# A change to a kernel

A Trainium2 kernel in raw Bass for eight cores. Each change is traced through the code before it is run; then its result is given, and at the end why.

## The inputs

The reference program's inputs, by name, type and shape, before any split over the cores:

~~~text
L0_attn_hidden_states: float32 [4, 2048, 2048]
L0_attn_w_q: float32 [128, 2048]
L0_attn_w_k: float32 [128, 2048]
L0_attn_w_v: float32 [128, 2048]
L0_attn_w_o: float32 [2048, 128]
L0_attn_gate: float32 [1]
L0_attn_M: float32 [128, 128]
L0_attn_z: float32 [128]
L0_ffn_w_gate: float32 [8192, 2048]
L0_ffn_w_up: float32 [8192, 2048]
L0_ffn_w_down: float32 [2048, 8192]
~~~

## The kernel

This version passes the check below. Parts that the changes do not touch are left out, as marked.

~~~python
import numpy as np
import concourse.bass as bass
import concourse.mybir as mybir
from concourse.bass_utils import run_bass_kernel_spmd
from contextlib import ExitStack
F32 = mybir.dt.float32
BF16 = mybir.dt.bfloat16
F16 = mybir.dt.float16
F8 = mybir.dt.float8e4
U16 = mybir.dt.uint16
Alu = mybir.AluOpType
Act = mybir.ActivationFunctionType
Axis = mybir.AxisListType
B, S, H, D, I = 4, 2048, 2048, 128, 8192
T = 1024
HT = T // 2
NC = H // 128
NG = I // 2048
EPS_ATT = 1e-6
EPS_LN = 1e-5
# ... lines 21 to 28 left out
Y_SCALE = 2.0 ** 32
# ... lines 30 to 39 left out
UNITS = units()
NU = len(UNITS)
# ... lines 42 to 53 left out
LAST = (NG - 1) * NC * 2
DN_ALL = NG * NC * 2
def part_buffer(e):
    return e % 2 if e % (2 * NC) < 4 else e % 4
def part_uses(e, b):
    return sum(1 for k in range(e) if part_buffer(k) == b)
def slots_to_quantize(u):
    if not 0 <= u < NU:
        return []
    kind, g, t = UNITS[u]
# ... lines 64 to 68 left out
def build_program():
    nc = bass.Bass("TRN2", target_bir_lowering=False)
    xown = nc.dram_tensor("xown", [NC, 128, T], F32, kind="ExternalInput").ap()
    xprev = nc.dram_tensor("xprev", [NC, 128, T], F32, kind="ExternalInput").ap()
    wqA = nc.dram_tensor("wqA", [128, H], F32, kind="ExternalInput").ap()
    wkA = nc.dram_tensor("wkA", [128, H], F32, kind="ExternalInput").ap()
    wvA = nc.dram_tensor("wvA", [128, H], F32, kind="ExternalInput").ap()
    woA = nc.dram_tensor("woA", [128, H], F32, kind="ExternalInput").ap()
    Mm = nc.dram_tensor("Mm", [D, D], F32, kind="ExternalInput").ap()
    zv = nc.dram_tensor("zv", [D, 1], F32, kind="ExternalInput").ap()
    gate = nc.dram_tensor("gate", [128, 1], F32, kind="ExternalInput").ap()
    cflag = nc.dram_tensor("cflag", [128, 1], F32, kind="ExternalInput").ap()
    umask = nc.dram_tensor("umask", [128, 128], F32, kind="ExternalInput").ap()
    identf = nc.dram_tensor("identf", [128, 128], F32, kind="ExternalInput").ap()
    swapf = nc.dram_tensor("swapf", [128, 128], F32, kind="ExternalInput").ap()
    onesh = nc.dram_tensor("onesh", [128, 128], F32, kind="ExternalInput").ap()
# ... lines 85 to 92 stand in the diff
        XQ = sb("XQ", [128, NC * T], BF16)
        INTER = sb("INTER", [128, NC * T])
        IQ = sb("IQ", [128, NC * T], BF16)
        WST = [sb("WST0", [128, 4096]), sb("WST1", [128, 4096])]
        ABS = sb("ABS", [128, 4096], BF16)
        Y16 = sb("Y16", [128, 4096], F16)
        WQ = [sb("WQ0", [128, 4096], BF16), sb("WQ1", [128, 4096], BF16)]
        YB = sb("YB", [128, 2 * HT])
        IM = sb("IM", [128, 4 * T], BF16)
        IABS, IRUN, IEM, IINV = (IM[:, i * T:(i + 1) * T] for i in range(4))
        Q8 = sb("Q8", [128, T], F8)
        AM = [sb("AM0", [128, 256], BF16), sb("AM1", [128, 256], BF16)]
        AMX = sb("AMX", [128, 256], BF16)
        WEM = sb("WEM", [128, 256], BF16)
        WINV = sb("WINV", [128, 256], BF16)
        swapb = sb("swapb", [128, 128], BF16)
        bank = [st.enter_context(nc.psum_tensor(f"bank{i}", [128, 512], F32)) for i in range(8)]
# ... lines 110 to 115 stand in the diff
        psG = lambda n, hf: ps(4 * gu_unit(n) + 2 * hf)
        psU = lambda n, hf: ps(4 * gu_unit(n) + 2 * hf + 1)
        psD = lambda e: ps(4 * dn_unit(e) + e % 4)
        hi_of = lambda ap: ap.bitcast(BF16).rearrange("p (n two) -> p n two", two=2)[:, :, 1]
        lo16 = lambda ap: ap.bitcast(U16).rearrange("p (n two) -> p n two", two=2)[:, :, 0]
        lobf = lambda ap: ap.bitcast(BF16).rearrange("p (n two) -> p n two", two=2)[:, :, 0]
        wtile = lambda v, i: WST[v % 2][:, i * 2048:(i + 1) * 2048]
        pair3 = lambda ap: ap.rearrange("p (i c m) -> p i c m", i=2, m=128)
        part = [YB[:, 0:HT], YB[:, HT:2 * HT], IABS[:].bitcast(F32), IRUN[:].bitcast(F32)]
        ypart = lambda e: part[part_buffer(e)]
        words = lambda a, n: IQ[:, 2 * a:2 * (a + n)].bitcast(F32)
# ... lines 127 to 141 left out
        exq = [words(512 * i, 512) for i in range(2)]
# ... lines 143 to 149 left out
        lsq = [words(a, 512) for a in (2048, 3072, 4096, 5120)]
        rstd = [words(2560, 512), words(4608, 512)]
        var = [words(3584, 512), words(5640, 512)]
        umask_s, onesh_s, swapf_s, ident_s = (YB[:, 128 * i:128 * (i + 1)] for i in range(4))
        gate_s, cflag_s, gs = YB[:, 512:513], YB[:, 513:514], YB[:, 514:516]
# ... lines 155 to 171 stand in the diff
        xp_cast, pkv_chunk, pk_exp, pk_min, pk_sig, pv_cp, s_mm, s_cp = (
            sem("xp_cast"), sem("pkv_chunk"), sem("pk_exp"), sem("pk_min"), sem("pk_sig"), sem("pv_cp"),
            sem("s_mm"), sem("s_cp"))
        v_ones, x_cast, x_add, x_mean, m_hi, m_lo, qk_mm, qk_exp, qk_min, qk_sig = (
            sem("v_ones"), sem("x_cast"), sem("x_add"), sem("x_mean"), sem("m_hi"), sem("m_lo"),
            sem("qk_mm"), sem("qk_exp"), sem("qk_min"), sem("qk_sig"))
        kv_mm, k_exp, k_min, k_sig, v_cp = sem("kv_mm"), sem("k_exp"), sem("k_min"), sem("k_sig"), sem("v_cp")
        a_mm, a_msk, st_mm, st_add, o_mm, o_den, o_rec, o_rg, o_mem, o_out, o_tr, o_cp = (
            sem("a_mm"), sem("a_msk"), sem("st_mm"), sem("st_add"), sem("o_mm"), sem("o_den"), sem("o_rec"),
            sem("o_rg"), sem("o_mem"), sem("o_out"), sem("o_tr"), sem("o_cp"))
        r_mm, r_ev, r_sq, ln_sum, ln_var, ln_rec, ln_std, ln_nrm = (
            sem("r_mm"), sem("r_ev"), sem("r_sq"), sem("ln_sum"), sem("ln_var"), sem("ln_rec"),
            sem("ln_std"), sem("ln_nrm"))
        x_abs, x_run, x_perm, x_max, x_em, x_inv, xq_y, xq_c, xq_o = (
            sem("x_abs"), sem("x_run"), sem("x_perm"), sem("x_max"), sem("x_em"), sem("x_inv"),
            sem("xq_y"), sem("xq_c"), sem("xq_o"))
        w_abs, w_stk, w_l1, w_l2, w_l3, w_am, w_perm, w_max, w_em, w_inv, w_y, w_mag, w_clip, w_q = (
            sem("w_abs"), sem("w_stk"), sem("w_l1"), sem("w_l2"), sem("w_l3"), sem("w_am"), sem("w_perm"),
            sem("w_max"), sem("w_em"), sem("w_inv"), sem("w_y"), sem("w_mag"), sem("w_clip"), sem("w_q"))
        gu_mm, i_silu, i_mul, i_abs, i_run, i_perm, i_max, i_em, i_inv = (
            sem("gu_mm"), sem("i_silu"), sem("i_mul"), sem("i_abs"), sem("i_run"), sem("i_perm"), sem("i_max"),
# ... lines 193 to 201 stand in the diff
            else:
                h.wait_ge(dn_mm, dn_index(v) + 4)
# ... lines 204 to 210 stand in the diff
                    h.wait_ge(i_mul, 2 * gu_index(p // 4) + (p % 4) // 2 + 1)
                else:
                    down_read(h, dn_index(p // 4) + p % 4 + 1)
        with nc.Block() as blk:
            @blk.sync
            def _(h):
                def load(v, i):
                    kind, g, t = UNITS[v]
                    if kind == "gu":
                        src = (wgA, wuA)[i][g, t]
                    else:
                        src = wdA[g, 2 * t + i]
                    if v >= 2:
                        h.wait_ge(w_y, 2 * (v - 2) + i + 1)
                    h.dma_start(out=wtile(v, i), in_=src).then_inc(d_w[v % 2][i], 16)
                def load_xp(c):
                    if c >= 8:
                        h.wait_ge(wat_cast, (c - 8) // 2 + 1)
                    h.dma_start(out=islot(c), in_=xprev[c]).then_inc(d_x[c], 16)
# ... lines 230 to 233 left out
                h.dma_start(out=umask_s, in_=umask).then_inc(d_const, 16)
                h.dma_start(out=onesh_s, in_=onesh).then_inc(d_const, 16)
                h.dma_start(out=swapf_s, in_=swapf).then_inc(d_const, 16)
                h.dma_start(out=ident_s, in_=identf).then_inc(d_const, 16)
                h.dma_start(out=gate_s, in_=gate).then_inc(d_const, 16)
                h.dma_start(out=cflag_s, in_=cflag).then_inc(d_const, 16)
                for i in range(2):
                    h.dma_start(out=mzs[i][:, 0:128], in_=Mm).then_inc(d_const, 16)
                    h.dma_start(out=mzs[i][:, 128:129], in_=zv).then_inc(d_const, 16)
# ... lines 243 to 253 left out
                    load_xp(c)
                for c in range(NC):
                    h.wait_ge(xp_cast, c + 1)
                    h.dma_start(out=islot(c), in_=xown[c]).then_inc(d_x[c], 16)
# ... lines 258 to 284 stand in the diff
                    h.wait_ge(w_am, v + 1)
                    if v >= 1:
                        h.wait_ge(w_max, v)
                    h.matmul(psP[:, (v % 2) * 256:(v % 2 + 1) * 256], swapb[:], AM[v % 2][:],
                             start=True, stop=True).then_inc(w_perm, 1)
                def perm_x(hf):
# ... lines 291 to 293 left out
                    h.matmul(psI[:], swapb[:], IRUN[:, hf * HT:(hf + 1) * HT], start=True, stop=True).then_inc(x_perm, 1)
                def perm_inter(g, hf):
                    h.wait_ge(i_run, (g + 1) * (NC - 1))
# ... lines 297 to 302 stand in the diff
                h.wait_ge(wat_cast, 2)
                h.wait_ge(zero_set, 1)
                clear_kv()
                for c in range(NC):
                    h.wait_ge(xp_cast, c + 1)
                    for k in range(8):
                        mm = h.matmul(kvbank(k), xbf(c)[:, k * 128:(k + 1) * 128], wkv[:, c * 256:(c + 1) * 256],
                                      start=False, stop=(c == NC - 1 and k >= 4))
                    mm.then_inc(pkv_chunk, 1)
                    if c == 7:
                        perm_weights(0)
                    if c == 11:
                        perm_weights(1)
                for k in range(8):
                    h.wait_ge(pk_sig, k + 1)
                    h.wait_ge(pv_cp, k + 1)
                    h.matmul(bank[4][:, 0:129], psk[k % 2], pv1[k % 2], start=(k == 0), stop=(k == 7)).then_inc(s_mm, 1)
# ... lines 320 to 323 left out
                for c in range(NC):
                    h.wait_ge(x_cast, c + 1)
                    for hf in range(2):
                        xs = XQ[:, c * T + hf * HT:c * T + (hf + 1) * HT]
                        h.matmul(bank[4 + 2 * hf][:], wqb[:, c * 128:(c + 1) * 128], xs, start=(c == 0), stop=(c == NC - 1))
                        mm = h.matmul(bank[5 + 2 * hf][:], wkv[:, c * 256:c * 256 + 128], xs,
                                      start=(c == 0), stop=(c == NC - 1))
                        if c == NC - 1:
                            mm.then_inc(qk_mm, 1)
                    for k in range(8):
                        mm = h.matmul(kvbank(k), xbf(c)[:, k * 128:(k + 1) * 128], wkv[:, c * 256:(c + 1) * 256],
                                      start=False, stop=(c == NC - 1 and k >= 4))
                mm.then_inc(kv_mm, 1)
# ... lines 337 to 374 left out
                h.matmul(bank[0][:, 384:512], obt[1], identb, start=True, stop=True).then_inc(o_tr, 1)
                h.wait_ge(wat_cast, 4)
                h.wait_ge(neg_set, 1)
                for hf in range(2):
                    h.wait_ge(o_cp, hf + 1)
                    h.wait_ge(m_lo, hf + 1)
                    for c in range(NC):
# ... lines 382 to 384 left out
                        h.matmul(rbank[n % 4][:], wob[:, c * 128:(c + 1) * 128], obf[:, hf * HT:(hf + 1) * HT],
                                 start=True, stop=False)
                        h.matmul(rbank[n % 4][:], negb, mhi[hf], start=False, stop=False)
                        h.matmul(rbank[n % 4][:], negb, mlo[hf], start=False, stop=True).then_inc(r_mm, 1)
                for hf in range(2):
                    for c in range(NC):
                        n = hf * NC + c
                        h.wait_ge(r_sq, n + 1)
                        h.matmul(bank[1 + hf][:], onesh_s, lsq[n % 4], start=(c == 0),
                                 stop=(c == NC - 1)).then_inc(ln_sum, 1)
                        if n == 4:
                            perm_weights(2)
                        if n == 20:
# ... lines 398 to 405 stand in the diff
                    for n, hf in ((0, 0), (0, 1), (1, 0)):
                        xs = XQ[:, c * T + hf * HT:c * T + (hf + 1) * HT]
                        h.matmul(psG(n, hf)[:], WQ[n][:, c * 128:(c + 1) * 128], xs, start=(c == 0), stop=(c == NC - 1))
                        mm = h.matmul(psU(n, hf)[:], WQ[n][:, 2048 + c * 128:2048 + (c + 1) * 128], xs,
# ... lines 410 to 415 stand in the diff
                    h.matmul(psG(1, 1)[:], WQ[1][:, c * 128:(c + 1) * 128], xs, start=(c == 0), stop=(c == NC - 1))
                    mm = h.matmul(psU(1, 1)[:], WQ[1][:, 2048 + c * 128:2048 + (c + 1) * 128], xs,
                                  start=(c == 0), stop=(c == NC - 1))
                mm.then_inc(gu_mm, 1)
                for v in range(2, NU):
                    kind, g, t = UNITS[v]
                    wq = WQ[v % 2]
                    after_group = kind is not None and v > 0 and UNITS[v - 1][0] == "gu" and UNITS[v - 1][2] == NC - 1
                    h.wait_ge(w_q, v + 1)
                    if kind == "gu":
                        n = gu_index(v)
                        for hf in range(2):
                            bank_read(h, 4 * v + 2 * hf - 5)
                            for c in range(NC):
                                xs = XQ[:, c * T + hf * HT:c * T + (hf + 1) * HT]
                                h.matmul(psG(n, hf)[:], wq[:, c * 128:(c + 1) * 128], xs,
                                         start=(c == 0), stop=(c == NC - 1))
                                mm = h.matmul(psU(n, hf)[:], wq[:, 2048 + c * 128:2048 + (c + 1) * 128], xs,
                                              start=(c == 0), stop=(c == NC - 1))
                                if c == NC - 1:
                                    mm.then_inc(gu_mm, 1)
                                if hf == 1 and c == 1 and after_group:
                                    perm_inter(UNITS[v - 1][1], 0)
                                if hf == 1 and c == 8 and after_group:
                                    perm_inter(UNITS[v - 1][1], 1)
                                if hf == 1 and c == NC - 1 and v + 2 < NU:
                                    perm_weights(v + 2)
# ... lines 443 to 474 stand in the diff
                    h.wait_ge(d_w[v % 2][i], 16 * (v // 2 + 1))
                    if v >= 1:
                        h.wait_ge(w_am, v)
                    h.activation(ABS[:, i * 2048:(i + 1) * 2048], hi_of(wtile(v, i)), Act.Abs).then_inc(w_abs, 1)
                def weight_sticky(v, i):
                    h.activation(lobf(wtile(v, i)), lo16(wtile(v, i)), Act.Copy, scale=STICKY).then_inc(w_stk, 1)
                def silu(n, hf):
                    h.wait_ge(gu_mm, 2 * n + hf + 1)
                    if n >= NC:
# ... lines 484 to 490 stand in the diff
                    h.wait_ge(i_mul, 2 * n + 2)
                    if t == 0:
                        if g == 0:
# ... lines 494 to 496 left out
                        if g >= 2:
                            h.wait_ge(d_acc[3], 16 * part_uses((g - 1) * 2 * NC, 3))
                        dst = IRUN
                    else:
                        if n >= 2:
                            h.wait_ge(i_run, g * (NC - 1) + t - 1)
                        if t == 1 and g >= 2:
                            h.wait_ge(d_acc[2], 16 * part_uses((g - 1) * 2 * NC, 2))
                        dst = IABS
                    h.activation(dst[:], hi_of(islot(t)), Act.Abs).then_inc(i_abs, 1)
                def down_copy(e):
                    h.wait_ge(dn_mm, e + 1)
                    b, g = part_buffer(e), e // (2 * NC)
                    if part_uses(e, b) > 0:
                        h.wait_ge(d_acc[b], 16 * part_uses(e, b))
                    if b == 2:
                        h.wait_ge(i_run, (g + 2) * (NC - 1))
                    if b == 3:
# ... lines 515 to 528 stand in the diff
                def square(n):
                    h.wait_ge(r_ev, n + 1)
                    if n >= 4:
                        h.wait_ge(ln_sum, n - 3)
                    h.activation(lsq[n % 4], ihalf(n % NC, n // NC), Act.Square).then_inc(r_sq, 1)
                def root(hf):
                    h.wait_ge(ln_rec, hf + 1)
                    h.activation(rstd[hf], var[hf], Act.Sqrt).then_inc(ln_std, 1)
                def norm_abs(hf, c):
                    n = hf * NC + c
                    h.wait_ge(ln_nrm, n + 1)
                    if c == 0:
                        dst = IRUN[:, hf * HT:(hf + 1) * HT]
                    else:
# ... lines 543 to 546 left out
                        dst = IABS[:, (c % 2) * HT:(c % 2 + 1) * HT]
                    h.activation(dst, hi_of(ihalf(c, hf)), Act.Abs).then_inc(x_abs, 1)
                for c in range(4):
                    cast_xp(c)
                h.wait_ge(d_const, 160)
                h.activation(gs[:, 0:1], gate_s, Act.Sigmoid).then_inc(gate_sig, 1)
# ... lines 553 to 570 left out
                for k in range(8):
# ... lines 572 to 574 left out
                    h.activation(pv1[k % 2][:, 0:128], kvbank(k)[:, 128:256], Act.Copy).then_inc(pv_cp, 1)
                    h.activation(pex[k % 2], kvbank(k)[:, 0:128], Act.Exp).then_inc(pk_exp, 1)
                for c in range(NC):
                    h.wait_ge(d_x[c], 32)
                    h.activation(xbf(c), islot(c), Act.Copy).then_inc(x_cast, 1)
                h.wait_ge(qk_mm, 2)
                for n in range(4):
                    if n >= 2:
                        h.wait_ge(qk_sig, n - 1)
                    h.activation(exq[n % 2], bank[4 + n][:], Act.Exp).then_inc(qk_exp, 1)
                h.wait_ge(kv_mm, 1)
                for i, k in enumerate(KV_ORDER):
                    if i >= 2:
                        h.wait_ge(k_sig, i - 1)
                    h.activation(v1m[k][:, 0:128], kvbank(k)[:, 128:256], Act.Copy).then_inc(v_cp, 1)
                    h.activation(pex[i % 2], kvbank(k)[:, 0:128], Act.Exp).then_inc(k_exp, 1)
                h.wait_ge(o_tr, 4)
                h.activation(obf[:, 0:HT], bank[0][:], Act.Copy).then_inc(o_cp, 1)
                for hf in range(2):
                    h.wait_ge(x_mean, hf + 1)
                    h.activation(mhi[hf], bank[1 + hf][:], Act.Copy).then_inc(m_hi, 1)
# ... lines 596 to 598 left out
                h.activation(obf[:, HT:2 * HT], bank[0][:], Act.Copy).then_inc(o_cp, 1)
                for n in range(4):
                    square(n)
                for i in range(2):
                    weight_sticky(2, i)
                for n in range(4, NC + 6):
                    square(n)
                    if n in (9, 12):
                        weight_abs(3, (n - 9) // 3)
                root(0)
                for c in range(NC):
# ... lines 610 to 620 stand in the diff
                silu(1, 0)
                for v in range(3, NU + 2):
                    w, u = v - 2, v - 1
                    if gu_index(w) is not None:
                        silu(gu_index(w), 1)
                    elif dn_index(w) is not None:
                        for e in range(dn_index(w) + 2, dn_index(w) + 4):
                            (down_copy if e < LAST else y_square)(e)
                    if v + 1 < NU:
# ... lines 630 to 632 left out
                    if v + 1 < NU:
# ... lines 634 to 636 left out
                    elif dn_index(u) is not None:
                        e = dn_index(u)
                        (down_copy if e < LAST else y_square)(e)
                    if v + 1 < NU:
                        weight_sticky(v + 1, 0)
                    if dn_index(u) is not None:
                        e = dn_index(u) + 1
# ... lines 644 to 654 stand in the diff
                    a = pair3(ABS[:])
                    h.wait_ge(w_abs, 2 * v + 2)
                    h.tensor_tensor(a[:, :, 0:8], a[:, :, 0:8], a[:, :, 8:16], Alu.max).then_inc(w_l1, 1)
                def tree2(v):
                    a = pair3(ABS[:])
                    h.wait_ge(w_l1, v + 1)
                    h.tensor_tensor(a[:, :, 0:4], a[:, :, 0:4], a[:, :, 4:8], Alu.max).then_inc(w_l2, 1)
                def tree3(v):
                    a = pair3(ABS[:])
                    h.wait_ge(w_l2, v + 1)
                    h.tensor_tensor(a[:, :, 0:2], a[:, :, 0:2], a[:, :, 2:4], Alu.max).then_inc(w_l3, 1)
                def tree4(v):
                    a = pair3(ABS[:])
# ... lines 668 to 685 left out
                def weight_div(v, i):
# ... lines 687 to 689 left out
                    h.scalar_tensor_tensor(Y16[:, i * 2048:(i + 1) * 2048].rearrange("p (c m) -> p c m", m=128),
                                           wtile(v, i).rearrange("p (c m) -> p c m", m=128), W_UNIT * 2.0, inv,
                                           Alu.mult, Alu.mult).then_inc(w_y, 1)
                def weight_round(v):
                    h.wait_ge(w_y, 2 * v + 2)
                    h.tensor_scalar(Y16[:].bitcast(U16), Y16[:].bitcast(U16), ROUND_512, -ROUND_512,
                                    Alu.add, Alu.add).then_inc(w_mag, 1)
# ... lines 697 to 699 left out
                def weight_mul(v):
# ... lines 701 to 705 left out
                    h.tensor_tensor(pair3(WQ[v % 2][:]), pair3(Y16[:]), em, Alu.mult).then_inc(w_q, 1)
                def x_scale(hf):
                    sl = slice(hf * HT, (hf + 1) * HT)
                    h.wait_ge(x_perm, hf + 1)
                    h.scalar_tensor_tensor(IRUN[:, sl], IRUN[:, sl], TINY, psI[:], Alu.max, Alu.max).then_inc(x_max, 1)
# ... lines 711 to 724 left out
                def x_mul(c):
                    h.wait_ge(xq_c, c + 1)
                    h.wait_ge(x_em, 2)
                    h.tensor_tensor(xbf(c), xbf(c), IEM[:], Alu.mult).then_inc(xq_o, 1)
                def inter_scale(g):
# ... lines 730 to 735 left out
                    if g > 0:
                        h.wait_ge(iq_o, NC * g)
# ... lines 738 to 745 left out
                def inter_div(k):
# ... lines 747 to 749 left out
                    h.scalar_tensor_tensor(Q8[:], islot(k % NC), A_UNIT * 2.0, IINV[:], Alu.mult, Alu.mult,
                                           saturate=False).then_inc(iq_y, 1)
                def inter_clip(k):
                    g, t = k // NC, k % NC
                    h.wait_ge(iq_y, k + 1)
                    if t == 0 and 1 <= g < NG - 1:
                        h.wait_ge(dn_mm, 2 * NC * g)
                    if t == 0 and g == NG - 1:
                        h.wait_ge(gu_mm, 2 * NC * NG)
                    h.tensor_scalar(inter_dst(k), Q8[:], A_MAX, -A_MAX, Alu.min, Alu.max).then_inc(iq_c, 1)
                def inter_mul(k):
                    h.wait_ge(iq_c, k + 1)
                    h.wait_ge(i_em, k // NC + 1)
                    h.tensor_tensor(inter_dst(k), inter_dst(k), IEM[:], Alu.mult).then_inc(iq_o, 1)
                def mul(n, hf):
                    dst = ihalf(n % NC, hf)
                    h.wait_ge(i_silu, 2 * n + hf + 1)
                    h.tensor_tensor(dst, dst, psU(n, hf)[:], Alu.mult).then_inc(i_mul, 1)
                def run_max(n):
                    g, t = n // NC, n % NC
                    if t == 0:
                        return
                    h.wait_ge(i_abs, n + 1)
                    if t > 1:
# ... lines 774 to 785 stand in the diff
                    weight_div(v, 0)
                    weight_div(v, 1)
                    weight_round(v)
# ... lines 789 to 794 left out
                def kv_sigma(i):
# ... lines 796 to 799 left out
                    h.scalar_tensor_tensor(skm[k], kvbank(k)[:, 0:128], 0.0, pex[i % 2], Alu.max, Alu.add).then_inc(k_sig, 1)
                def scan(k):
# ... lines 802 to 807 left out
                    h.tensor_tensor(msk[k % 2], pa[:, 0:128], umask_s, Alu.mult).then_inc(a_msk, 1)
                    if k < 7:
# ... lines 810 to 812 left out
                        h.tensor_tensor(mzs[(k + 1) % 2][:, 129:258], mzs[k % 2][:, 129:258], pa[:, 256:385],
                                        Alu.add).then_inc(st_add, 1)
                    h.wait_ge(o_mm, k + 1)
                    h.tensor_single_scalar(den, po[:, 128:258:129], EPS_ATT, Alu.add).then_inc(o_den, 1)
                    h.wait_ge(o_den, k + 1)
                    h.reciprocal(rec, den).then_inc(o_rec, 1)
                    h.wait_ge(o_rec, k + 1)
                    h.tensor_tensor(rgs, rec, gs, Alu.mult).then_inc(o_rg, 1)
                    h.wait_ge(o_rg, k + 1)
                    h.tensor_single_scalar(mout, po[:, 0:128], rgs[:, 0:1], Alu.mult).then_inc(o_mem, 1)
# ... lines 823 to 825 left out
                    h.scalar_tensor_tensor(obt[k % 2], po[:, 129:257], rgs[:, 1:2], mout, Alu.mult,
                                           Alu.add).then_inc(o_out, 1)
                def mean_low(hf):
                    h.wait_ge(m_hi, hf + 1)
                    h.tensor_tensor(mlo[hf], bank[1 + hf][:], mhi[hf], Alu.subtract).then_inc(m_lo, 1)
                def variance(hf):
                    h.wait_ge(ln_sum, (hf + 1) * NC)
                    h.tensor_single_scalar(var[hf], bank[1 + hf][:], EPS_LN, Alu.add).then_inc(ln_var, 1)
                    h.wait_ge(ln_var, hf + 1)
                    h.reciprocal(var[hf], var[hf]).then_inc(ln_rec, 1)
# ... lines 836 to 853 left out
                h.wait_ge(d_const, 160)
                h.tensor_copy(swapb[:], swapf_s).then_inc(cst_bf, 1)
                h.tensor_copy(identb, ident_s).then_inc(cst_bf, 1)
                h.wait_ge(gate_sig, 1)
                h.tensor_scalar(gs[:, 1:2], gs[:, 0:1], -1.0, 1.0, Alu.mult, Alu.add).then_inc(gate_two, 1)
# ... lines 859 to 864 left out
                h.tensor_reduce(wsum, wat[3], Axis.X, Alu.add).then_inc(w_sum, 1)
                h.wait_ge(w_sum, 1)
                h.tensor_single_scalar(wmean, wsum, 1.0 / H, Alu.mult).then_inc(w_mean, 1)
                h.wait_ge(w_mean, 1)
                h.tensor_single_scalar(wob, wat[3], wmean, Alu.subtract).then_inc(wat_cast, 1)
# ... lines 870 to 872 left out
                for k in range(8):
# ... lines 874 to 878 left out
                    h.scalar_tensor_tensor(psk[k % 2], kvbank(k)[:, 0:128], 0.0, pex[k % 2], Alu.max,
                                           Alu.add).then_inc(pk_sig, 1)
                h.wait_ge(s_mm, 8)
                h.tensor_single_scalar(mzs[0][:, 129:258], bank[4][:, 0:129], cflag_s, Alu.mult).then_inc(s_cp, 1)
                for c in range(1, NC):
# ... lines 884 to 886 left out
                    for hf in range(2):
# ... lines 888 to 890 left out
                        h.tensor_tensor(acc_x, ihalf(0, hf) if c == 1 else acc_x, ihalf(c, hf), Alu.add).then_inc(x_add, 1)
                for n in range(4):
                    dst = (sqT, skT)[n % 2][:, (n // 2) * HT:(n // 2 + 1) * HT]
# ... lines 894 to 896 left out
                    h.scalar_tensor_tensor(dst, bank[4 + n][:], 0.0, exq[n % 2], Alu.max, Alu.add).then_inc(qk_sig, 1)
# ... lines 898 to 907 left out
                for n in range(2 * NC):
                    dst = ihalf(n % NC, n // NC)
                    h.wait_ge(r_mm, n + 1)
                    h.tensor_tensor(dst, dst, rbank[n % 4][:], Alu.add).then_inc(r_ev, 1)
# ... lines 912 to 914 left out
                for hf in range(2):
                    variance(hf)
                    h.wait_ge(ln_std, hf + 1)
                    for c in range(NC + 2):
                        if c < NC:
                            dst = ihalf(c, hf)
                            h.tensor_tensor(dst, dst, rstd[hf], Alu.mult).then_inc(ln_nrm, 1)
# ... lines 922 to 936 left out
                for v in range(3, NU + 2):
# ... lines 938 to 979 left out
                    else:
# ... lines 981 to 1006 left out
                        if v + 1 < NU:
                            tree3(v + 1)
                        if v < NU:
                            weight_round(v)
                        if v + 1 < NU:
                            tree4(v + 1)
                        if v < NU:
                            weight_clip(v)
                            weight_mul(v)
                    if gu_index(u) is not None:
                        mul(gu_index(u), 0)
                    elif dn_index(u) is not None:
# ... lines 1019 to 1061 stand in the diff
    a = a.reshape((64, 2, 16) + a.shape[1:])
    return np.moveaxis(a, (2, 1, 0), (0, 1, 2)).reshape((16, 128) + a.shape[3:])
def kernel(L0_attn_hidden_states, L0_attn_w_q, L0_attn_w_k, L0_attn_w_v, L0_attn_w_o,
           L0_attn_gate, L0_attn_M, L0_attn_z, L0_ffn_w_gate, L0_ffn_w_up, L0_ffn_w_down):
    f = lambda a: np.asarray(a, dtype=np.float32)
    x = f(L0_attn_hidden_states).reshape(B * S, H)
    xT = [np.ascontiguousarray(rows_of_h(x[c * T:(c + 1) * T].T)) for c in range(8)]
    proj = lambda w: np.ascontiguousarray(rows_of_h(f(w).T).transpose(1, 0, 2).reshape(128, H))
    wqA, wkA, wvA = proj(L0_attn_w_q), proj(L0_attn_w_k), proj(L0_attn_w_v)
    woA = np.ascontiguousarray(rows_of_h(f(L0_attn_w_o)).transpose(2, 0, 1).reshape(128, H))
    Mm = np.ascontiguousarray(f(L0_attn_M))
    zz = np.ascontiguousarray(f(L0_attn_z).reshape(D, 1))
    gate = np.ascontiguousarray(np.broadcast_to(f(L0_attn_gate).reshape(1, 1), (128, 1)))
# ... lines 1075 to 1084 left out
    onesh = np.full((128, 128), 1.0 / H, dtype=np.float32)
    zeros_x = np.zeros((NC, 128, T), dtype=np.float32)
    cf1 = np.ones((128, 1), dtype=np.float32)
    cf0 = np.zeros((128, 1), dtype=np.float32)
# ... lines 1089 to 1092 left out
    for c in range(8):
        in_maps.append({
            "xown": xT[c], "xprev": xT[c - 1] if c % 2 == 1 else zeros_x,
            "wqA": wqA, "wkA": wkA, "wvA": wvA, "woA": woA, "Mm": Mm, "zv": zz, "gate": gate,
            "cflag": cf1 if c % 2 == 1 else cf0, "umask": umask, "identf": ident, "swapf": swap, "onesh": onesh,
            "wgA": wgA, "wuA": wuA, "wdA": wdA,
        })
# ... lines 1100 to 1105 stand in the diff
~~~

## The check

Each version is built for the chip and then run in the instruction-level simulator with its race detector on. The run must end, and the outputs must be finite and agree with the reference within bounds. A version can fail by a data race, a semaphore race, a deadlock, NaN or inf, wrong values, a read of memory that it has not written, or a refusal by the build. The simulator fills memory that was never written with NaN and refuses most reads of bytes that still belong to an earlier tile.

## Change 1, to the kernel above

~~~diff
--- before.py
+++ after.py
@@ -85,8 +85,8 @@
     wgA = nc.dram_tensor("wgA", [NG, NC, 128, H], F32, kind="ExternalInput").ap()
     wuA = nc.dram_tensor("wuA", [NG, NC, 128, H], F32, kind="ExternalInput").ap()
     wdA = nc.dram_tensor("wdA", [NG, NC, 128, H], F32, kind="ExternalInput").ap()
-    yout = nc.dram_tensor("y", [NC, 128, T], F32, kind="ExternalOutput").ap()
-    resd = nc.dram_tensor("resd", [NC, 128, T], F32, kind="Internal").ap()
+    yout = nc.dram_tensor("y", [8, 128, H], F32, kind="ExternalOutput").ap()
+    resd = nc.dram_tensor("resd", [NC // 2, 128, 8, 2, 128], F32, kind="Internal").ap()
     with ExitStack() as st:
         sem = lambda n: st.enter_context(nc.semaphore(n))
         sb = lambda n, shp, dt=F32: st.enter_context(nc.sbuf_tensor(n, shp, dt))
@@ -110,6 +110,7 @@
         psP, psI = bank[6], bank[7]
         kvbank = lambda k: bank[k % 4][:, (k // 4) * 256:(k // 4 + 1) * 256]
         rbank = (bank[3], bank[4], bank[5], bank[7])
+        turn_bank = lambda n: (bank[0], bank[3], bank[4], bank[5])[n % 4] if n < NC else psI
         islot = lambda t: INTER[:, t * T:(t + 1) * T]
         ihalf = lambda t, hf: INTER[:, t * T + hf * HT:t * T + (hf + 1) * HT]
         ps = lambda p: bank[p % 6]
@@ -155,17 +156,24 @@
         identb = YB[:, 516:580].bitcast(BF16)
         negb = YB[:, 580:644].bitcast(BF16)
         pex = [YB[:, 644 + 128 * i:772 + 128 * i] for i in range(2)]
-        acc = [words(512 * i, 512) for i in range(2)]
-        acc2 = [words(1024 + 512 * i, 512) for i in range(2)]
-        ysq = [words(2048 + 512 * i, 512) for i in range(4)]
-        fmsq = [words(4096 + 512 * i, 512) for i in range(2)]
-        frstd = [words(5120 + 512 * i, 512) for i in range(2)]
-        d_const, d_spill, d_onesh = sem("d_const"), sem("d_spill"), sem("d_onesh")
+        turned = [words(a, 512) for a in (0, 512, 1024, 1536, 6656, 7168)]
+        yt = INTER[:].rearrange("p (j k m) -> p j k m", k=8, m=256)
+        sums = YB[:, 512:640]
+        ysum = lambda k, s, j: sums[:, k * 16 + s * 8 + j:k * 16 + s * 8 + j + 1]
+        junk = [YB[:, 256 * i:256 * (i + 1)] for i in range(2)]
+        tot = [YB[:, 640 + 16 * b:644 + 16 * b] for b in range(4)]
+        avg = [YB[:, 644 + 16 * b:648 + 16 * b] for b in range(4)]
+        fvar = [YB[:, 648 + 16 * b:650 + 16 * b] for b in range(4)]
+        fstd = [YB[:, 650 + 16 * b:652 + 16 * b] for b in range(4)]
+        off = YB[:, 704:712]
+        yres = [words(2048 * k, 2048) for k in range(4)] + [WST[k // 2][:, (k % 2) * 2048:(k % 2 + 1) * 2048] for k in range(4)]
+        d_const = sem("d_const")
+        d_turn = [sem(f"d_turn{i}") for i in range(6)]
         d_wat = [sem(f"d_wat{i}") for i in range(4)]
         d_x = [sem(f"d_x{c}") for c in range(NC)]
         d_w = [[sem(f"d_w{s}{i}") for i in range(2)] for s in range(2)]
         d_acc = [sem(f"d_acc{i}") for i in range(4)]
-        d_rl = [sem(f"d_rl{j}") for j in range(NC)]
+        d_rl = [sem(f"d_rl{j}") for j in range(NC // 2)]
         d_out = sem("d_out")
         wat_cast, w_sum, w_mean, cst_bf, neg_set, zero_set, gate_sig, gate_two = (
             sem("wat_cast"), sem("w_sum"), sem("w_mean"), sem("cst_bf"), sem("neg_set"), sem("zero_set"), sem("gate_sig"), sem("gate_two"))
@@ -193,9 +201,10 @@
             sem("i_em"), sem("i_inv"))
         iq_y, iq_c, iq_o = sem("iq_y"), sem("iq_c"), sem("iq_o")
         dn_mm, dn_cp, dn_add = sem("dn_mm"), sem("dn_cp"), sem("dn_add")
-        y_sq, y_acc, y_acc2, y_sum, y_msq, y_var, y_rec, y_std, y_cen, y_nrm = (
-            sem("y_sq"), sem("y_acc"), sem("y_acc2"), sem("y_sum"), sem("y_msq"), sem("y_var"), sem("y_rec"),
-            sem("y_std"), sem("y_cen"), sem("y_nrm"))
+        t_mm, t_cp = sem("t_mm"), sem("t_cp")
+        y_sq, y_tot, y_avg, y_msq, y_var, y_rec, y_std, y_off, y_nrm_s, y_nrm_v = (
+            sem("y_sq"), sem("y_tot"), sem("y_avg"), sem("y_msq"), sem("y_var"), sem("y_rec"), sem("y_std"),
+            sem("y_off"), sem("y_nrm_s"), sem("y_nrm_v"))
         def multiplied(h, v):
             if gu_index(v) is not None:
                 h.wait_ge(gu_mm, 2 * gu_index(v) + 2)
@@ -204,7 +213,7 @@
         def down_read(h, n):
             h.wait_ge(dn_cp, min(n, LAST))
             if n > LAST:
-                h.wait_ge(dn_add, n - LAST)
+                h.wait_ge(dn_add, 2 * (n - LAST))
         def bank_read(h, p):
             if p >= 0:
                 if gu_index(p // 4) is not None:
@@ -258,27 +267,28 @@
                 for v in range(2, 5):
                     for i in range(2):
                         load(v, i)
-                for c in range(NC):
-                    h.wait_ge(ln_nrm, NC + c + 1)
-                    h.dma_start(out=resd[c], in_=islot(c)).then_inc(d_spill, 16)
+                for n in range(2 * NC):
+                    h.wait_ge(t_cp, n + 1)
+                    c, hf = n % NC, n // NC
+                    h.dma_start(out=resd[c // 2][:, 4 * hf:4 * hf + 4, c % 2, :],
+                                in_=turned[n % 6].rearrange("p (k m) -> p k m", m=128)).then_inc(d_turn[n % 6], 16)
                 for v in range(5, NU):
                     for i in range(2):
                         load(v, i)
                     if UNITS[v - 4][0] == "dn" and UNITS[v - 4][1] == NG - 2:
-                        for j in (2 * UNITS[v - 4][2], 2 * UNITS[v - 4][2] + 1):
-                            e = (NG - 2) * NC * 2 + 2 * j
-                            h.wait_ge(iq_y, (NG - 1) * NC + j + 1)
-                            for k in (e, e + 1):
-                                h.wait_ge(d_acc[part_buffer(k)], 16 * (part_uses(k, part_buffer(k)) + 1))
-                            h.dma_start(out=islot(j), in_=resd[j]).then_inc(d_rl[j], 16)
-                for b in range(4):
-                    h.wait_ge(d_acc[b], 16 * part_uses(LAST, b))
-                h.dma_start(out=onesh_s, in_=onesh).then_inc(d_onesh, 16)
-                for c in range(NC):
-                    for hf in range(2):
-                        h.wait_ge(y_nrm, 2 * c + hf + 1)
-                        h.dma_start(out=yout[c][:, hf * HT:(hf + 1) * HT], in_=ihalf(c, hf)).then_inc(d_out, 16)
-                h.wait_ge(d_out, 16 * 2 * NC)
+                        j = UNITS[v - 4][2]
+                        e = (NG - 2) * NC * 2 + 4 * j
+                        h.wait_ge(iq_y, (NG - 1) * NC + 2 * j + 2)
+                        for k in range(e, e + 4):
+                            h.wait_ge(d_acc[part_buffer(k)], 16 * (part_uses(k, part_buffer(k)) + 1))
+                        h.dma_start(out=yt[:, j], in_=resd[j].rearrange("p k i m -> p k (i m)")).then_inc(d_rl[j], 16)
+                for k in range(8):
+                    if k % 2 == 0:
+                        h.wait_ge(y_nrm_s, k // 2 + 1)
+                    else:
+                        h.wait_ge(y_nrm_v, k // 2 + 1)
+                    h.dma_start(out=yout[k], in_=yres[k]).then_inc(d_out, 16)
+                h.wait_ge(d_out, 16 * 8)
             @blk.tensor
             def _(h):
                 def perm_weights(v):
@@ -297,6 +307,17 @@
                     if hf > 0 or g > 0:
                         h.wait_ge(i_max, 2 * g + hf)
                     h.matmul(psI[:], swapb[:], IRUN[:, hf * HT:(hf + 1) * HT], start=True, stop=True).then_inc(i_perm, 1)
+                def turn(n):
+                    c, hf = n % NC, n // NC
+                    tb = turn_bank(n)
+                    h.wait_ge(ln_nrm, n + 1)
+                    if n >= NC:
+                        h.wait_ge(t_cp, n)
+                    elif n >= 4:
+                        h.wait_ge(t_cp, n - 3)
+                    for q in range(4):
+                        mm = h.transpose(tb[:, q * 128:(q + 1) * 128], ihalf(c, hf)[:, q * 128:(q + 1) * 128], ident_s)
+                    mm.then_inc(t_mm, 1)
                 def clear_kv():
                     for k in range(4):
                         h.matmul(bank[k][:], zeros[:, 0:128], zeros, start=True, stop=False)
@@ -398,8 +419,11 @@
                             perm_weights(3)
                 h.wait_ge(r_ev, 2 * NC)
                 perm_x(0)
+                for n in range(NC):
+                    turn(n)
                 perm_x(1)
                 h.wait_ge(ln_var, 2)
+                h.wait_ge(t_cp, NC)
                 h.wait_ge(w_q, 2)
                 for c in range(NC):
                     h.wait_ge(xq_o, c + 1)
@@ -410,6 +434,7 @@
                                       start=(c == 0), stop=(c == NC - 1))
                         if c == NC - 1:
                             mm.then_inc(gu_mm, 1)
+                    turn(NC + c)
                 bank_read(h, 1)
                 for c in range(NC):
                     xs = XQ[:, c * T + HT:c * T + 2 * HT]
@@ -443,32 +468,26 @@
                     else:
                         e0 = dn_index(v)
                         src = IQ if g < NG - 1 else XQ
-                        for i in range(2):
-                            for hf in range(2):
-                                e = e0 + 2 * i + hf
-                                bank_read(h, 4 * v + 2 * i + hf - 6)
-                                if i == 0 and hf == 0:
-                                    h.wait_ge(iq_o, (g + 1) * NC)
+                        w3 = pair3(wq[:])
+                        for b in range(4):
+                            e = e0 + b
+                            bank_read(h, 4 * v + b - 6)
+                            if b == 0:
+                                h.wait_ge(iq_o, (g + 1) * NC)
+                            for q in range(2):
+                                k = 2 * b + q
+                                dst = psD(e)[:, q * 256:(q + 1) * 256].rearrange("p (i m) -> p i m", i=2)
                                 for c in range(NC):
-                                    mm = h.matmul(psD(e)[:], wq[:, i * 2048 + c * 128:i * 2048 + (c + 1) * 128],
-                                                  src[:, c * T + hf * HT:c * T + (hf + 1) * HT],
+                                    mm = h.matmul(dst, src[:, c * T + k * 128:c * T + (k + 1) * 128], w3[:, :, c, :],
                                                   start=(c == 0), stop=(c == NC - 1))
-                                mm.then_inc(dn_mm, 1)
-                                if i == 1 and hf == 0:
-                                    if after_group:
-                                        perm_inter(UNITS[v - 1][1], 0)
-                                if i == 1 and hf == 1:
-                                    if after_group:
-                                        perm_inter(UNITS[v - 1][1], 1)
-                                    if v + 2 < NU:
-                                        perm_weights(v + 2)
-                h.wait_ge(d_onesh, 16)
-                for hf in range(2):
-                    h.wait_ge(y_acc, 2 * (NC - 1) + hf + 1)
-                    h.wait_ge(y_acc2, 2 * (NC - 1) + hf + 1)
-                    h.wait_ge(dn_add, DN_ALL - LAST)
-                    h.matmul(bank[hf][:], onesh_s, acc[hf], start=True, stop=True)
-                    h.matmul(bank[2 + hf][:], onesh_s, acc2[hf], start=True, stop=True).then_inc(y_sum, 1)
+                            mm.then_inc(dn_mm, 1)
+                            if b == 2 and after_group:
+                                perm_inter(UNITS[v - 1][1], 0)
+                            if b == 3:
+                                if after_group:
+                                    perm_inter(UNITS[v - 1][1], 1)
+                                if v + 2 < NU:
+                                    perm_weights(v + 2)
             @blk.scalar
             def _(h):
                 def weight_abs(v, i):
@@ -484,7 +503,6 @@
                         h.wait_ge(iq_y, n - NC + 1)
                     elif n == 0 and hf == 0:
                         h.wait_ge(xq_y, NC)
-                        h.wait_ge(d_spill, 16 * NC)
                     h.activation(ihalf(n % NC, hf), psG(n, hf)[:], Act.Silu, scale=SILU_SCALE).then_inc(i_silu, 1)
                 def inter_abs(n):
                     g, t = n // NC, n % NC
@@ -515,14 +533,22 @@
                         h.wait_ge(i_inv, g + 2)
                     h.activation(ypart(e), psD(e)[:], Act.Copy, scale=Y_SCALE).then_inc(dn_cp, 1)
                 def y_square(e):
-                    k = e - LAST
-                    j, hf = k // 2, k % 2
-                    h.wait_ge(dn_add, k + 1)
-                    if k >= 4:
-                        h.wait_ge(y_acc2, k - 3)
-                    elif k == 0:
-                        h.wait_ge(dn_mm, LAST)
-                    h.activation(ysq[k % 4], ihalf(j, hf), Act.Square).then_inc(y_sq, 1)
+                    j, b = (e - LAST) // 4, (e - LAST) % 4
+                    if e == LAST:
+                        for i in range(2):
+                            h.wait_ge(d_acc[i], 16 * part_uses(LAST, i))
+                    for k in (2 * b, 2 * b + 1):
+                        h.wait_ge(dn_add, 8 * j + k + 1)
+                        if 8 * j + k >= 2:
+                            h.wait_ge(y_sq, 8 * j + k - 1)
+                        h.activation(junk[k % 2], yt[:, j, k, :], Act.Square, accum_out=ysum(k, 1, j)).then_inc(y_sq, 1)
+                def turn_copy(n):
+                    h.wait_ge(t_mm, n + 1)
+                    if n >= 6:
+                        h.wait_ge(d_turn[n % 6], 16 * (n // 6))
+                    elif n < 4:
+                        h.wait_ge(r_mm, 2 * NC)
+                    h.activation(turned[n % 6], turn_bank(n)[:], Act.Copy).then_inc(t_cp, 1)
                 def cast_xp(c):
                     h.wait_ge(d_x[c], 16)
                     h.activation(xbf(c), islot(c), Act.Copy).then_inc(xp_cast, 1)
@@ -610,11 +636,15 @@
                     norm_abs(0, c)
                     if c < NC - 6:
                         square(NC + 6 + c)
-                weight_sticky(3, 0)
                 root(1)
                 for c in range(NC):
                     norm_abs(1, c)
-                weight_sticky(3, 1)
+                    turn_copy(c)
+                weight_sticky(3, 0)
+                for c in range(NC):
+                    turn_copy(NC + c)
+                    if c == 7:
+                        weight_sticky(3, 1)
                 silu(0, 0)
                 silu(0, 1)
                 inter_abs(0)
@@ -644,11 +674,13 @@
                         (down_copy if e < LAST else y_square)(e)
                     if v + 1 < NU:
                         weight_sticky(v + 1, 1)
-                for hf in range(2):
-                    h.wait_ge(y_sum, hf + 1)
-                    h.activation(fmsq[hf], bank[hf][:], Act.Square).then_inc(y_msq, 1)
-                    h.wait_ge(y_rec, hf + 1)
-                    h.activation(frstd[hf], fmsq[hf], Act.Sqrt).then_inc(y_std, 1)
+                for b in range(4):
+                    h.wait_ge(y_rec, b + 1)
+                    h.activation(fstd[b], fvar[b], Act.Sqrt).then_inc(y_std, 1)
+                    h.wait_ge(y_off, b + 1)
+                    h.wait_ge(iq_o, NG * NC)
+                    h.activation(yres[2 * b].rearrange("p (j m) -> p j m", m=256), yt[:, :, 2 * b, :], Act.Identity,
+                                 bias=off[:, b:b + 1], scale=fstd[b][:, 0:1]).then_inc(y_nrm_s, 1)
             @blk.vector
             def _(h):
                 def tree1(v):
@@ -774,12 +806,33 @@
                         h.wait_ge(i_run, g * (NC - 1) + t - 1)
                     h.tensor_tensor(IRUN[:], IRUN[:], IABS[:], Alu.max).then_inc(i_run, 1)
                 def y_add(e):
-                    k = e - LAST
-                    j, hf = k // 2, k % 2
+                    j, b = (e - LAST) // 4, (e - LAST) % 4
                     h.wait_ge(dn_mm, e + 1)
                     h.wait_ge(d_rl[j], 16)
-                    h.scalar_tensor_tensor(ihalf(j, hf), psD(e)[:], Y_SCALE, ihalf(j, hf), Alu.mult,
-                                           Alu.add).then_inc(dn_add, 1)
+                    if e == LAST:
+                        for i in range(2):
+                            h.wait_ge(d_acc[i], 16 * part_uses(LAST, i))
+                    for q in range(2):
+                        k = 2 * b + q
+                        h.scalar_tensor_tensor(yt[:, j, k, :], psD(e)[:, q * 256:(q + 1) * 256], Y_SCALE, yt[:, j, k, :],
+                                               Alu.mult, Alu.add, accum_out=ysum(k, 0, j)).then_inc(dn_add, 1)
+                def y_statistics(b):
+                    h.wait_ge(y_sq, 2 * NC * 4 - 6 + 2 * b)
+                    h.wait_ge(dn_add, 2 * NC * 4 - 6 + 2 * b)
+                    h.tensor_reduce(tot[b], sums[:, 32 * b:32 * (b + 1)].rearrange("p (r j) -> p r j", j=8), Axis.X,
+                                    Alu.add).then_inc(y_tot, 1)
+                    h.wait_ge(y_tot, b + 1)
+                    h.tensor_single_scalar(avg[b], tot[b], 1.0 / H, Alu.mult).then_inc(y_avg, 1)
+                    h.wait_ge(y_avg, b + 1)
+                    mean, square = avg[b][:, 0:4:2], avg[b][:, 1:4:2]
+                    h.tensor_tensor(tot[b][:, 0:2], mean, mean, Alu.mult).then_inc(y_msq, 1)
+                    h.wait_ge(y_msq, b + 1)
+                    h.scalar_tensor_tensor(fvar[b], square, EPS_LN, tot[b][:, 0:2], Alu.add, Alu.subtract).then_inc(y_var, 1)
+                    h.wait_ge(y_var, b + 1)
+                    h.reciprocal(fvar[b], fvar[b]).then_inc(y_rec, 1)
+                    h.wait_ge(y_std, b + 1)
+                    h.scalar_tensor_tensor(off[:, b:b + 1], avg[b][:, 0:1], -1.0, fstd[b][:, 0:1], Alu.mult,
+                                           Alu.mult).then_inc(y_off, 1)
                 def quantize(v):
                     weight_max(v)
                     weight_pow(v)
@@ -1019,43 +1072,23 @@
                         for e in range(dn_index(u), dn_index(u) + 2):
                             if e >= LAST:
                                 y_add(e)
-                for hf in range(2):
-                    h.wait_ge(y_sum, hf + 1)
-                    h.wait_ge(y_msq, hf + 1)
-                    h.scalar_tensor_tensor(fmsq[hf], bank[2 + hf][:], EPS_LN, fmsq[hf], Alu.add,
-                                           Alu.subtract).then_inc(y_var, 1)
-                    h.wait_ge(y_var, hf + 1)
-                    h.reciprocal(fmsq[hf], fmsq[hf]).then_inc(y_rec, 1)
-                h.wait_ge(y_std, 2)
-                for c in range(NC):
-                    for hf in range(2):
-                        dst = ihalf(c, hf)
-                        h.tensor_tensor(dst, dst, bank[hf][:], Alu.subtract).then_inc(y_cen, 1)
-                        h.wait_ge(y_cen, 2 * c + hf + 1)
-                        h.tensor_tensor(dst, dst, frstd[hf], Alu.mult).then_inc(y_nrm, 1)
+                for b in range(4):
+                    y_statistics(b)
+                    k = 2 * b + 1
+                    h.tensor_scalar(yres[k].rearrange("p (j m) -> p j m", m=256), yt[:, :, k, :], avg[b][:, 2:3],
+                                    fstd[b][:, 1:2], Alu.subtract, Alu.mult).then_inc(y_nrm_v, 1)
             @blk.gpsimd
             def _(h):
-                h.wait_ge(d_spill, 16 * NC)
+                for i in range(6):
+                    h.wait_ge(d_turn[i], 16 * len(range(i, 2 * NC, 6)))
                 for e in range(LAST):
-                    j, hf = (e // 2) % NC, e % 2
-                    if e >= 2 * NC and j == 0 and hf == 0:
-                        for b in range(4):
-                            h.wait_ge(d_acc[b], 16 * part_uses(e, b))
+                    j, b = (e // 4) % (NC // 2), e % 4
+                    if e >= 2 * NC and j == 0 and b == 0:
+                        for i in range(4):
+                            h.wait_ge(d_acc[i], 16 * part_uses(e, i))
                     h.wait_ge(dn_cp, e + 1)
-                    h.dma_start(out=resd[j][:, hf * HT:(hf + 1) * HT], in_=ypart(e),
+                    h.dma_start(out=resd[j][:, 2 * (e % 4):2 * (e % 4) + 2].rearrange("p k i m -> p (k i m)"), in_=ypart(e),
                                 accum_op=Alu.add).then_inc(d_acc[part_buffer(e)], 16)
-                for k in range(2 * NC):
-                    j, hf = k // 2, k % 2
-                    h.wait_ge(dn_add, k + 1)
-                    h.wait_ge(y_sq, k + 1)
-                    if j == 0:
-                        h.tensor_copy(acc[hf], ihalf(j, hf)).then_inc(y_acc, 1)
-                        h.tensor_copy(acc2[hf], ysq[k % 4]).then_inc(y_acc2, 1)
-                    else:
-                        h.wait_ge(y_acc, k - 1)
-                        h.tensor_tensor(acc[hf], acc[hf], ihalf(j, hf), Alu.add).then_inc(y_acc, 1)
-                        h.wait_ge(y_acc2, k - 1)
-                        h.tensor_tensor(acc2[hf], acc2[hf], ysq[k % 4], Alu.add).then_inc(y_acc2, 1)
     return nc
 _NC_CACHE = [None]
 def rows_of_h(a):
@@ -1100,6 +1133,6 @@
     res = run_bass_kernel_spmd(nc, in_maps, core_ids=list(range(8)))
     out = []
     for r in res.results:
-        y = np.asarray(r["y"]).reshape(16, 2, 64, T)
-        out.append(y.transpose(3, 2, 1, 0).reshape(T, H))
+        y = np.asarray(r["y"]).reshape(T, 16, 2, 64)
+        out.append(y.transpose(0, 3, 2, 1).reshape(T, H))
     return np.concatenate(out, axis=0).reshape(B, S, H)
~~~

### Trace

1. Hunks in order.
 - Output and `resd` shapes become token-major.
 - `turn_bank` names banks 0, 3, 4, 5, then `psI` (bank 7).
 - IQ/YB views: `turned`, `yt`, `sums`, `junk`, `tot`/`avg`/`fvar`/`fstd`, `off`, `yres` (IQ and WST). Semaphores `d_turn[6]` and 8 `d_rl` replace `d_spill` and `d_onesh`.
 - Semaphores `t_mm`, `t_cp`, `y_tot`, `y_avg`, `y_off`, `y_nrm_s`, `y_nrm_v` are new.
 - `down_read` doubles its `dn_add` threshold.
 - Sync: spills from `turned`, reloads by j into `yt`, stores `yres`.
 - Tensor: `turn`, and down-matmuls with activations stationary.
 - Scalar: `y_square` with `accum_out`, `turn_copy`, moved `weight_sticky(3, ...)`, final `Sqrt` and `Identity`.
 - Vector: `y_add` in two pieces, `y_statistics`, final `tensor_scalar`.
 - GpSimd: waits on `d_turn`, accumulates into the new `resd`; its adds go away.
 - Host: the output permutation.

2. Shapes. INTER has 16 * 1024 = 16384 floats; `yt` as (j, 8, 256) gives j = 8. `resd[j]` holds 8 * 2 * 128 = 2048 floats per partition, equal to `yt[:, j]`. A spill of c=5, hf=1 goes to `resd[2][:, 4:8, 1, :]`, 4 * 128 = 512 elements, equal to one `turned` slot. An accumulate of e covers two k of 256 floats, 512, equal to `ypart(e)`. YB small views: `sums` 512..639, `tot[3]` at 688, `fstd[3]` ends at 700, `off` 704..711. No overlap.

3. Turn banks, first half. `turn(0)` writes bank 0 and turns 1 to 3 write banks 3, 4, 5. Were those still being read? Tensor waits `r_ev` >= 32 first, so the rbank reads are over; bank 0 was copied out before, since tensor waited `o_cp` 2. `turn(4)` waits `t_cp` 1, `turn(15)` waits 12. Then `h.wait_ge(t_cp, NC)` precedes the gate matmuls on banks 0, 2, 4 and their partners. Closed.

4. Second half on bank 7. `turn(16)` follows `perm_x(1)`. The reader `x_scale(1)` bumps `x_max`; `x_mul` waits `x_em` 2, and the gate loop waits `xq_o` c+1 before `turn(NC + c)`. `turn(17)` waits `t_cp` 17. Reads precede writes. The transposes are fp32 in and fp32 out with `ident_s`, which the Trainium skill permits for a transpose into PSUM.

5. Does the order of tensor and scalar lock? `turn(4)` needs `turn_copy(0)`, issued after `norm_abs(1, 0)`, which needs `ln_nrm` 17. That needs vector's second half, with `root(1)` ahead of it on scalar; `perm_x(0)` already stands before the turns. The copies stay below `perm_x(1)`'s position: `turn(15)` needs `t_cp` 12. `turn_copy(16)` needs `xq_o` 1, which printed lines let vector reach without `weight_sticky(3, 0)` (parts of that stretch are left out). No cycle is visible.

6. `turned` reuse: `turn_copy(6)` waits `d_turn[0]` 16, `turn_copy(31)` waits `d_turn[1]` 80, that is n = 25. DMAs 26 to 31 are waited for only by GpSimd. Slots 0 and 1 of `turned` cover IQ words 0..1023, which `inter_clip(0)` and `inter_clip(1)` would write for group 0 if `inter_dst` is slot k of IQ; the definition is left out. Is there a wait between? None printed on vector: `inter_clip` at g = 0 waits `iq_y` only. Much work separates the two (16 gate units), and weight loads queued behind on sync are consumed in between, yet the skill's DMA page says completion is not FIFO per issuing engine. This remains a possible race, dependent on hidden lines and on what the detector orders.

7. INTER overwritten by `silu(0, 0)`: scalar has passed `turn_copy(31)`, hence `t_mm` 32, so every transpose has read its source. The removed `d_spill` wait is covered there, because the spill no longer reads INTER. GpSimd waits all `d_turn`: `len(range(0, 32, 6))` = 6, and 5 for i = 2 to 5, matching the 32 spills, before accumulating into `resd`.

8. Down matmul: stationary is 128 tokens of `src`, moving is `w3[:, :, c, :]` of 2 * 128 = 256 columns, and the output is 256 columns of one bank. Two groups q = 0, 1 share a bank, but q = 0 finishes all 16 c before q = 1 starts, so the second `start` clears bits over completed data only. Fine.

9. Counts on the last group. `LAST` = (NG-1) * 16 * 2 = 3 * 32 = 96 and `DN_ALL` = 128, so 32 values of e reach `y_add` and `y_square`. j = (e - 96) // 4 runs 0..7 and b 0..3. `y_add(e)` loops `for q in range(2)`, each instruction ending `.then_inc(dn_add, 1)`: e = 96 gives 1 and 2; e = 112 (j = 4, b = 0) gives 33 and 34; e = 127 gives 63 and 64. `y_square` likewise adds two per e: its waits `8 * j + k + 1` top out at 56 + 7 + 1 = 64. `down_read` with n = 128 asks 2 * 32 = 64. All agree that the final value is 64.

10. Can `y_statistics` be satisfied? It opens with `h.wait_ge(y_sq, 2 * NC * 4 - 6 + 2 * b)` and the same number on `dn_add`. NC = H // 128 = 16, so b = 0 asks 128 - 6 = 122; b = 3 asks 128. Readiness of block b after the last j would be 56 + 2b + 2 = 58 + 2b, which is 64 - 6 + 2b. Could the unit count be double? `wdA[g, 2 * t + i]` over an axis of 16 gives t 0..7; `d_rl` has 8 entries; `yt` has 8 slots of j. So 64 is final. No other printed line increments `y_sq` or `dn_add`, and the final section has no further `y_add`.

11. Consequence: vector stops before `y_statistics(0)`'s `tensor_reduce`. Scalar stops at `h.wait_ge(y_rec, 1)`, and sync at `h.wait_ge(y_nrm_s, 1)` before storing `yout[0]`. Nothing can release them.

12. Remaining places. `yres[0]` to `[3]` in IQ are written after `iq_o` 64 and after the last adds; WST is free by then. Host: token row k * 128 + p, column j * 256 + i * 128 + m matches a (T, 16, 2, 64) view. Both close.

13. Ranking: the wait for 122 on a count that ends at 64 fails on every schedule. The `turned` overlap of step 6 is only possible and rests on unseen lines. The run is expected to stall at the first `y_statistics` with no output stored.

Verdict before the run: it deadlocks (chance of passing: 3 in 100).

### Result

The version deadlocked.

~~~text
DeadlockException: Deadlock detected!
simulate(): machine quiescent with 5 timeline(s) still parked — deadlock:
  Core 0: DVE is stuck at I-17354 (EventSemaphore, just before kernel.py:822): y_sq (Sem235) is 64 and must be >= 122. Everything found on this core that adds to it has run; ACT I-12688 (Activation, kernel.py:544) is the last in program order.
  Core 0: SP is stuck at I-608 (EventSemaphore, just before kernel.py:290): y_nrm_s (Sem243) is 0 and must be >= 1. ACT I-12693 (Activation, kernel.py:682) would add 1, but comes 4 instructions after I-12689, where ACT is stuck; 3 more instructions would add to it.
  Core 0: ACT is stuck at I-12689 (EventSemaphore, just before kernel.py:679): y_rec (Sem240) is 0 and must be >= 1. DVE I-17364 (Reciprocal, kernel.py:832) would add 1, but comes 10 instructions after I-17354, where DVE is stuck; 3 more instructions would add to it.
  Core 0: PL is stuck at I-17632 (EventSemaphore, just after kernel.py:1090): barrier_Pool_Activation_PE_DVE_SP_gather (Sem96) is 1 and must be >= 4. ACT I-17623 (Drain, just after kernel.py:682) would add 1, but comes 21 instructions after I-12689, where ACT is stuck; 2 more instructions would add to it.
  Core 0: PE is stuck at I-17626 (EventSemaphore, just after kernel.py:481): barrier_Pool_Activation_PE_DVE_SP_release (Sem97) is 0 and must be >= 1. PL I-17633 (EventSemaphore) would add 4, but comes 1 instruction after I-17632, where PL is stuck.
~~~

## Trying a fix

Step 10 found this fault: DVE's wait for `y_sq` at 122 is its `2 * NC * 4 - 6 + 2 * b` at b = 0, against the final 64. SP and ACT follow from step 11. The factor 4 must be 2 in both opening waits of `y_statistics`, `dn_add` included.

~~~diff
--- before.py
+++ after.py
@@ -818,6 +818,6 @@
                                                Alu.mult, Alu.add, accum_out=ysum(k, 0, j)).then_inc(dn_add, 1)
                 def y_statistics(b):
-                    h.wait_ge(y_sq, 2 * NC * 4 - 6 + 2 * b)
-                    h.wait_ge(dn_add, 2 * NC * 4 - 6 + 2 * b)
+                    h.wait_ge(y_sq, 2 * NC * 2 - 6 + 2 * b)
+                    h.wait_ge(dn_add, 2 * NC * 2 - 6 + 2 * b)
                     h.tensor_reduce(tot[b], sums[:, 32 * b:32 * (b + 1)].rearrange("p (r j) -> p r j", j=8), Axis.X,
                                     Alu.add).then_inc(y_tot, 1)
~~~

The thresholds become 58, 60, 62 and 64, exactly the counts after both token blocks of b at j = 7, so no needed sum is missed and 64 is reachable. The final section now runs for the first time: a wrong value, a race on `yres` or a layout slip may show there. Its waits appear complete when followed through, and the earlier `turned` overlap raised no message, so passing is likely. Chance of passing: 87 in 100.

The patched version passed the check.

The run confirms that both waits of `y_statistics` end and that the final section, reached for the first time, stores outputs within bounds; the patched version was not run on a chip. The patch cures the fault and gives up no part of the change. The waits still cover all eight j for each block b, so no needed order is lost. No other printed threshold needed mending.

## Why change 1 failed

The deciding rule is arithmetic in the code: a wait for at least a count above the final count of a semaphore that is only incremented never ends, on any schedule. Before the change the last stage waited for `y_acc` at `2 * (NC - 1) + hf + 1`, at most 32, which its `2 * NC` increments reached. A chip would hang too (not run); the Trainium skill's page on debugging hangs names unsatisfiable semaphore waits as a cause.

The trace in hindsight. The forecast was right, and by the right cause: steps 9, 10 and 11 decided it and hold.

Step 5 holds as far as the printed lines go: `turn(15)` needs `t_cp` 12, since 15 - 3 = 12, and all sixteen first-half turns stand before `perm_x(1)`. Step 1 is wrong in listing `yt` among the IQ/YB views: `yt` is a view of `INTER`, as step 2 uses it. Its line on semaphores is loose too: `d_rl` stood before with `NC` = 16 entries and is cut to 8, so it replaces neither `d_spill` nor `d_onesh`. Nothing later rests on either slip.

Steps 5 and 6 rested partly on left-out lines. Step 6 also overstates its doubt about spills still reading `turned`. Within one queue of one DMA engine, a later packet's write comes after an earlier packet's read, so a later weight load can order those reads where it uses the same rings. How the packets are spread over the engines is not printed. The patched version keeps those lines and the check reported no race.

To carry over. When a change gives a semaphore a new number of increments per loop trip, multiply out its final count and compare it with every threshold that waits on it, the last-stage formulas included.
